# A change to a kernel

A Trainium2 kernel in raw Bass. Each change is traced through the code before it is run; then its result is given, and at the end why.

## The inputs

From the reference program:

~~~python
kernel_name = 'mk_adj_resnorm_d1_adj_r2_5a28fe'
_drawn_inputs = setup_inputs
def setup_inputs(seed: int=0):
    np.random.seed(seed)
    _w = jnp.asarray
    def _rec_inputs():
        import jax
        import jax.numpy as jnp
        _gk = jax.random.key(seed)
        x = 7.22e-05 + 1 * jax.random.normal(jax.random.fold_in(_gk, 1), (128, 128, 512), jnp.float32)
        _a = jax.random.bernoulli(jax.random.fold_in(_gk, 2), 0.125, (128, 128, 128))
        _a = jnp.logical_or(_a, jnp.swapaxes(_a, -1, -2))
        _a = jnp.logical_or(_a, jnp.eye(128, dtype=bool))
        _af = _a.astype(jnp.float32)
        _af = _af * jax.random.uniform(jax.random.fold_in(_gk, 3), (128, 128, 128), jnp.float32, 0.05, 4.42607)
        adj = _af
        return (x, adj)
    x, adj = _rec_inputs()
    def _L0_gnn_setup():
        import jax, jax.numpy as jnp
        import numpy as np
        NUM_HEADS = 16
        key = jax.random.key(seed)
        ks = jax.random.split(key, 7)
        B, N, D = (16, 256, 512)
        return {'x': jax.random.normal(ks[0], (B, N, D), dtype=jnp.float32), 'spatial_encoding': jax.random.normal(ks[1], (B, N, N), dtype=jnp.float32), 'edge_encoding': jax.random.normal(ks[2], (B, N, N), dtype=jnp.float32), 'Wq': jax.random.normal(ks[3], (D, D), dtype=jnp.float32) * D ** (-0.5), 'Wk': jax.random.normal(ks[4], (D, D), dtype=jnp.float32) * D ** (-0.5), 'Wv': jax.random.normal(ks[5], (D, D), dtype=jnp.float32) * D ** (-0.5), 'Wo': jax.random.normal(ks[6], (D, D), dtype=jnp.float32) * D ** (-0.5)}
    _L0_gnn_all = _L0_gnn_setup()
    _L0_gnn_in = {k: v for k, v in _L0_gnn_all.items() if k in ('Wq', 'Wk', 'Wv', 'Wo')}
    del _L0_gnn_all
    return {'x': x, 'adj': adj, 'L0_gnn_Wq': _L0_gnn_in['Wq'], 'L0_gnn_Wk': _L0_gnn_in['Wk'], 'L0_gnn_Wv': _L0_gnn_in['Wv'], 'L0_gnn_Wo': _L0_gnn_in['Wo']}
def setup_inputs(seed=0):
    import zlib
    import numpy as np
    out = dict(_drawn_inputs(seed))
    spreads = {}
    factors = {}
    for name, (base, spread) in spreads.items():
        noise = np.random.default_rng([zlib.crc32(name.encode()), seed]).standard_normal(out[name].shape)
        drawn = base * np.exp(spread * noise) if base else spread * noise
        out[name] = jnp.asarray(drawn.astype(out[name].dtype))
    for name, factor in factors.items():
        out[name] = (out[name] * factor).astype(out[name].dtype)
    return out
~~~

## The kernel

This version passes the check below. Parts that the changes do not touch are left out, as marked.

~~~python
from contextlib import ExitStack
import concourse.bass as bass
from concourse import mybir
F32 = mybir.dt.float32
F32R = mybir.dt.float32r
ALU = mybir.AluOpType
ACT = mybir.ActivationFunctionType
AX = mybir.AxisListType
P = 128
GRAPHS = 128
NODES = 128
D = 512
HEADS = 16
HD = D // HEADS
CH = D // P
TILES = CH
TH = HEADS // TILES
EARLY_TILES = 2
GG = 4
GROUPS = GRAPHS // GG
PHASES = GROUPS * TILES
PAIR = 2
BANKS = 3
SCALE = float(D) ** -0.5
EPS = 1e-5
BIG = 3.0e38
INF = float("inf")
ORDER = "kqvo"
WEIGHT = {"q": 0, "k": 1, "v": 2, "o": 3}
PLAN = [[("k", 1, 0), ("q", 1, 0), ("v", 0, 1), ("v", 1, 1)],
# ... lines 31 to 42 stand in the diff
    if f < 0:
        plan, g = BEFORE, 0
    elif f == 0:
        plan = FIRST_PHASE
    elif f == PHASES:
        plan = AFTER
    elif g == GROUPS - 1:
        plan = LAST_PLAN[t]
    else:
        plan = PLAN[t]
        if g == 0:
            plan = [p for p in plan if p[0] != "o"]
    return [(kind, g + ahead, index) for kind, index, ahead in plan]
def count(kind, g, index):
# ... lines 57 to 67 stand in the diff
    return tile + TILES if g % PAIR and tile < EARLY_TILES else tile
def window_chunk(f):
    g, t = f // TILES, f % TILES
    chunk = {3: (g + 2, 1), 0: (g + 1, 3)}.get(t)
    return chunk if chunk and 2 <= chunk[0] < GROUPS and f < PHASES else None
def late_chunk(f):
    g, t = f // TILES, f % TILES
    chunk = {2: (g + 2, 0), 3: (g + 2, 2)}.get(t)
    return chunk if chunk and 2 <= chunk[0] < GROUPS and f < PHASES else None
def build(nc, xt_d, x_d, adj_d, wq_d, wk_d, wv_d, wo_d, out_d):
    ctx = ExitStack()
    with ctx:
        def sb(name, shape, dt=F32):
            return ctx.enter_context(nc.sbuf_tensor(name, shape, dt))
        def bank(name):
            return ctx.enter_context(nc.psum_tensor(name, [P, 512], F32))
        def sem(name):
            return ctx.enter_context(nc.semaphore(name))
        w_hi = sb("w_hi", [P, 4, CH, D], F32R)
        w_lo = sb("w_lo", [P, 4, CH, D], F32R)
        xt_raw = sb("xt_raw", [P, 2, 512])
        xt_hi = sb("xt_hi", [P, PAIR, CH, 512], F32R)
        xt_lo = sb("xt_lo", [P, PAIR, CH, 512], F32R)
        q_sb = sb("q_sb", [P, 2, 512])
        k_sb = sb("k_sb", [P, 2, 512])
        v_sb = sb("v_sb", [P, PAIR, GG, D])
        x_sb = sb("x_sb", [P, GG, D])
        adj_sb = sb("adj_sb", [P, PAIR, GG, NODES])
        neg_a = sb("neg_a", [P, GG, TH, NODES])
        e_sb = sb("e_sb", [P, GG, TH, NODES])
        e_t = sb("e_t", [P, GG, TH, NODES])
        o_hi = sb("o_hi", [P, TILES + EARLY_TILES, 512], F32R)
        o_lo = sb("o_lo", [P, TILES + EARLY_TILES, 512], F32R)
        ident = sb("ident", [P, P])
        constants = sb("constants", [P, 5])
        ones, eps, minus_half, one_and_half, minus_one = (constants[:, c:c + 1] for c in range(5))
        neg_max = sb("neg_max", [P, GG, TH])
        neg_min = sb("neg_min", [P, GG, TH])
        sums = sb("sums", [P, GG, TH])
        recip = sb("recip", [P, GG, TH])
        abs_max = sb("abs_max", [P, GG, TH])
        nonzero = sb("nonzero", [P, GG, TH])
        r_inv = sb("r_inv", [P, GG, TH])
        ln_stats = sb("ln_stats", [P, 2, 6])
        mean_var = sb("mean_var", [P, GG, 2])
        ln_tmp = sb("ln_tmp", [P, 7])
        rstd = sb("rstd", [P, GG])
        shift = sb("shift", [P, GG])
        ps_w = [bank(f"ps_w{n}") for n in range(BANKS)]
        ps_s = [bank(f"ps_s{h}") for h in range(TH)]
        ps_o = bank("ps_o")
        consts = sem("consts")
        CONSTS = 7
        w_loaded = {(kind, c): sem(f"w{kind}_loaded{c}") for kind in ORDER for c in range(CH)}
        w_hi_done = sem("w_hi_done")
        w_lo_done = sem("w_lo_done")
        wo_lo_done = sem("wo_lo_done")
# ... lines 125 to 130 stand in the diff
        xt0_lo_done = sem("xt0_lo_done")
        xt_lo_done = sem("xt_lo_done")
        made = {kind: sem(f"{kind}_made") for kind in "qkvo"}
        v_copied = sem("v_copied")
        q_copied = sem("q_copied")
        k_copied = sem("k_copied")
        scores_done = sem("scores_done")
        biased = sem("biased")
        min_done = sem("min_done")
        exp_done = sem("exp_done")
        turned = sem("turned")
        turned_copied = sem("turned_copied")
        values_done = sem("values_done")
        abs_done = sem("abs_done")
        nonzero_done = sem("nonzero_done")
        recip_done = sem("recip_done")
        r_done = sem("r_done")
        normalised = sem("normalised")
        o_hi_done = sem("o_hi_done")
        o_lo_done = sem("o_lo_done")
        added = sem("added")
        stats_done = sem("stats_done")
        mean_done = sem("mean_done")
        pool_step = sem("pool_step")
        rstd_done = sem("rstd_done")
        normed = sem("normed")
        stored = sem("stored")
        w_stage = {"k": v_sb[:, 1], "q": e_sb[:, :].rearrange("p a b c -> p a (b c)"),
# ... lines 159 to 169 stand in the diff
            def load_chunk(g, c):
                if g >= GROUPS:
                    return
                if g > 2 or c >= 2:
                    before = CH * g + c - 2
                    sp.wait_ge(xt_hi_done, before + 1)
                    sp.wait_ge(xt_lo_done, before + 1 - CH)
                sp.dma_start(xt_raw[:, c % 2, :], xt_d[g, c]).then_inc(xt_loaded[c % 2], 16)
# ... lines 178 to 184 stand in the diff
                    sp.wait_ge(wo_lo_done, CH)
                else:
                    sp.wait_ge(stored, 16 * GG * g)
# ... lines 188 to 194 stand in the diff
                stage_w("v", c)
            sp.dma_start(adj_sb[:, 0], adj_d[0]).then_inc(adj_loaded[0], 16)
            for c in range(CH):
                stage_chunk(1, c)
            for c in range(CH):
                stage_w("o", c)
            for g in range(GROUPS):
                store(g - 2, 3)
                if g + 1 < GROUPS:
                    if g:
                        sp.wait_ge(biased, GG * TILES * g)
                    sp.dma_start(adj_sb[:, (g + 1) % PAIR], adj_d[g + 1]).then_inc(adj_loaded[(g + 1) % PAIR], 16)
                if g:
# ... lines 208 to 220 stand in the diff
        @block.gpsimd
        def _(pool):
            pool.memset(ident[:, :], 0.0).then_inc(consts, 1)
            pool.memset(ones, 1.0).then_inc(consts, 1)
            pool.memset(eps, EPS).then_inc(consts, 1)
            pool.memset(minus_half, -0.5).then_inc(consts, 1)
            pool.memset(one_and_half, 1.5).then_inc(consts, 1)
            pool.memset(minus_one, -1.0).then_inc(consts, 1)
            pool.wait_ge(consts, 6)
            pool.affine_select(out=ident[:, :], in_=ident[:, :], compare_op=ALU.not_equal, fill=1.0,
                               base=0, pattern=[[-1, P]], channel_multiplier=1).then_inc(consts, 1)
            pool.wait_ge(consts, CONSTS)
            def rest(out, whole, hi):
                return pool.tensor_tensor(out, whole, hi.bitcast(F32), ALU.subtract)
            def chunk_lo(chunk):
                if chunk:
                    g, c = chunk
                    pool.wait_ge(xt_hi_done, CH * g + c + 1)
                    rest(xt_lo[:, g % PAIR, c, :], xt_raw[:, c % 2, :], xt_hi[:, g % PAIR, c, :]).then_inc(xt_lo_done, 1)
            def ln(f, s):
                todo = slots(f)
                if not -len(todo) <= s < len(todo) or todo[s][0] != "o":
                    return
                _, g, i = todo[s]
                n = count("o", g, i)
                ve, minus_mean, y, vy, vyy, half, left = (ln_tmp[:, c:c + 1] for c in range(7))
                def own(c):
# ... lines 248 to 253 stand in the diff
                own(1)
                pool.tensor_tensor(y, ve, minus_half, ALU.pow).then_inc(pool_step, 1)
                own(3)
                pool.tensor_tensor(vy, ve, y, ALU.mult).then_inc(pool_step, 1)
                own(4)
                pool.tensor_tensor(vyy, vy, y, ALU.mult).then_inc(pool_step, 1)
                own(5)
                pool.tensor_tensor(half, vyy, minus_half, ALU.mult).then_inc(pool_step, 1)
                own(6)
                pool.tensor_tensor(left, half, one_and_half, ALU.add).then_inc(pool_step, 1)
                own(7)
                pool.tensor_tensor(rstd[:, i:i + 1], y, left, ALU.mult).then_inc(pool_step, 1)
                own(8)
                pool.tensor_tensor(shift[:, i:i + 1], minus_mean, rstd[:, i:i + 1], ALU.mult).then_inc(rstd_done, 1)
            for c in range(CH):
                pool.wait_ge(xt_hi_done, CH + c + 1)
                rest(xt_lo[:, 1, c, :], xt_stage[1, c], xt_hi[:, 1, c, :]).then_inc(xt_lo_done, 1)
            for c in range(CH):
                pool.wait_ge(w_hi_done, 3 * CH + c + 1)
                rest(w_lo[:, WEIGHT["o"], c, :], w_stage["o"][:, c], w_hi[:, WEIGHT["o"], c, :]).then_inc(wo_lo_done, 1)
            for f in range(PHASES):
                if f:
                    ln(f - 1, -1)
# ... lines 277 to 288 stand in the diff
                    pe.matmul(out, lhs_lo(c), rhs_hi(c), start=(c == 0), stop=False)
                    pe.matmul(out, lhs_hi(c), rhs_lo(c), start=False, stop=False)
                for c in range(chunks):
                    last = pe.matmul(out, lhs_hi(c), rhs_hi(c), start=False, stop=(c == chunks - 1))
                return last
            def wait_bank(u):
                if u >= BANKS:
                    kind, g, index = USES[u - BANKS]
                    n = count(kind, g, index)
                    if kind == "t":
                        pe.wait_ge(turned_copied, n)
                    elif kind == "k":
                        pe.wait_ge(k_copied, n)
                    elif kind == "q":
# ... lines 303 to 311 stand in the diff
                par = g % PAIR
# ... lines 313 to 319 stand in the diff
                else:
                    last = split_product(out, CH, lambda c: o_hi[:, o_slot(g, c), cols],
                                         lambda c: o_lo[:, o_slot(g, c), cols],
# ... lines 323 to 344 stand in the diff
                if f:
                    pe.wait_ge(biased, GG * f)
                slot = f % TILES % 2
                for i in range(GG):
                    nodes = slice(i * NODES, (i + 1) * NODES)
                    for h in range(TH):
                        rows = slice(HD * h, HD * (h + 1))
# ... lines 352 to 380 stand in the diff
                        continue
# ... lines 382 to 393 stand in the diff
                return act.activation(out, in_, ACT.Copy, scale=scale)
            def take(f, s):
                todo = slots(f)
                if not -len(todo) <= s < len(todo) or todo[s][0] == "o":
                    return
                kind, g, index = todo[s]
                in_ = ps_w[USE[kind, g, index] % BANKS][:, :]
                act.wait_ge(made[kind], count(kind, g, index))
                if kind == "v":
                    copy(v_sb[:, g % PAIR, index, :], in_).then_inc(v_copied, 1)
                elif kind == "q":
                    copy(q_sb[:, index % 2, :], in_, SCALE).then_inc(q_copied, 1)
                else:
                    copy(k_sb[:, index % 2, :], in_).then_inc(k_copied, 1)
            def weight_hi(kind):
                for c in range(CH):
                    act.wait_ge(w_loaded[kind, c], 16)
                    copy(w_hi[:, WEIGHT[kind], c, :], w_stage[kind][:, c]).then_inc(w_hi_done, 1)
            def staged_hi(g, c):
                act.wait_ge(xt_staged[g, c], 16)
                copy(xt_hi[:, g, c, :], xt_stage[g, c]).then_inc(xt_hi_done, 1)
            def chunk_hi(chunk):
                if chunk:
                    g, c = chunk
                    if c == 0:
                        act.wait_ge(made["q"], TILES * (g - 1))
                    act.wait_ge(xt_loaded[c % 2], 16 * (2 * (g - 2) + c // 2 + 1))
                    copy(xt_hi[:, g % PAIR, c, :], xt_raw[:, c % 2, :]).then_inc(xt_hi_done, 1)
            def normalise(f, s):
                todo = slots(f)
# ... lines 424 to 430 stand in the diff
                if f:
                    act.wait_ge(turned, count("t", f - 1, i))
                act.wait_ge(biased, count("t", f, i))
                for h in range(TH):
# ... lines 435 to 449 stand in the diff
                if free > 0:
# ... lines 451 to 456 stand in the diff
                copy(w_hi[:, WEIGHT["k"], c, :], w_stage["k"][:, c]).then_inc(w_hi_done, 1)
            weight_hi("q")
            take(-1, 0)
            weight_hi("v")
# ... lines 461 to 471 stand in the diff
                    act.wait_ge(w_lo_done, 2 * CH)
                for i in range(GG):
                    exps(f, i)
                    if f == 0:
                        take(f, i)
                    elif i == 1 and n > 1:
                        take(f, 0)
                    elif i == 3 and n > 2:
                        take(f, 1)
                if f:
                    values_hi(f - 1)
                    normalise(f - 1, -1)
                chunk_hi(late_chunk(f))
                if f == 0:
                    weight_hi("o")
                    for s in range(GG, n - 1):
# ... lines 488 to 497 stand in the diff
        def _(dve):
            def rest(out, whole, hi):
                return dve.tensor_tensor(out, whole, hi.bitcast(F32), ALU.subtract)
            def weight_lo(kind, c):
                dve.wait_ge(w_hi_done, CH * ORDER.index(kind) + c + 1)
                w = WEIGHT[kind]
                rest(w_lo[:, w, c, :], w_stage[kind][:, c], w_hi[:, w, c, :]).then_inc(w_lo_done, 1)
            def double_adj(g):
                dve.wait_ge(adj_loaded[g % PAIR], 16 * (g // PAIR + 1))
                adj = adj_sb[:, g % PAIR].rearrange("p a b -> p (a b)")
                dve.tensor_scalar(adj, adj, 2.0, None, ALU.mult).then_inc(adj_done, 1)
            def values_lo(f):
                g, t = f // TILES, f % TILES
# ... lines 511 to 531 stand in the diff
                g = f // TILES
                dve.wait_ge(scores_done, f + 1)
                dve.wait_ge(adj_done, g + 1)
                if f:
                    dve.wait_ge(exp_done, GG * f)
                    dve.wait_ge(abs_done, f)
                for i in range(GG):
                    for h in range(TH):
                        last = dve.tensor_tensor_reduce(
                            out=neg_a[:, i, h, :], in0=ps_s[h][:, i * NODES:(i + 1) * NODES],
# ... lines 542 to 561 stand in the diff
                if f:
# ... lines 563 to 575 stand in the diff
                for i in range(2 * half, 2 * half + 2):
                    dve.scalar_tensor_tensor(out=e_sb[:, i], in0=e_sb[:, i], scalar=BIG,
                                             in1=r_inv[:, i].unsqueeze(2).to_broadcast([P, TH, NODES]),
                                             op0=ALU.min, op1=ALU.mult).then_inc(normalised, 1)
            for c in range(CH):
                dve.wait_ge(xt_hi_done, c + 1)
                rest(xt_lo[:, 0, c, :], xt_stage[0, c], xt_hi[:, 0, c, :]).then_inc(xt0_lo_done, 1)
                weight_lo("k", c)
            for c in range(CH):
                weight_lo("q", c)
            for c in range(CH):
# ... lines 587 to 612 stand in the diff
    from concourse.bass_utils import run_bass_kernel_spmd
    x, adj = np.asarray(x), np.asarray(adj)
    def turned(w):
        return np.ascontiguousarray(np.asarray(w).T.reshape(CH, P, D).transpose(1, 0, 2))
    xg = x.reshape(GROUPS, GG, NODES, D)
    arrays = {
        "xt": np.ascontiguousarray(xg.reshape(GROUPS, GG * NODES, CH, P).transpose(0, 2, 3, 1)),
        "x": np.ascontiguousarray(xg.transpose(0, 2, 1, 3)),
        "adj": np.ascontiguousarray(adj.reshape(GROUPS, GG, NODES, NODES).transpose(0, 2, 1, 3)),
        "wq": turned(L0_gnn_Wq),
        "wk": turned(L0_gnn_Wk),
        "wv": turned(L0_gnn_Wv),
        "wo": turned(L0_gnn_Wo),
    }
    nc = bacc.Bacc("TRN2", target_bir_lowering=False, num_devices=1)
    aps = [nc.dram_tensor(name, a.shape, F32, kind="ExternalInput").ap() for name, a in arrays.items()]
    out = nc.dram_tensor("out", [GROUPS, NODES, GG, D], F32, kind="ExternalOutput").ap()
# ... lines 630 to 633 left out
~~~

## The check

Each version is built for the chip and then run in the instruction-level simulator with its race detector on. The run must end, and the outputs must be finite and agree with the reference within bounds. A version can fail by a data race, a semaphore race, a deadlock, NaN or inf, wrong values, a read of memory that it has not written, or a refusal by the build. The simulator fills memory that was never written with NaN and refuses most reads of bytes that still belong to an earlier tile. The race detector takes semaphore waits and drains, with what follows from them, as order. Queue order serves between TensorE's matmuls and transposes, except in the row-tile case below; on another engine it does not order a compute instruction's write after an earlier compute instruction's read, whatever the distance. It also counts as data races, when nothing orders them, two engines on one PSUM bank and 32-partition quadrant, reads included; two matmuls from different row tiles of one tiling mode into one bank and quadrant; and two Pool instructions in which different Q7 cores both read or both write the same 16 partitions, the cores being counted from each operand's start partition. A wait on an engine's compute instruction covers its earlier compute instructions. Most reads of SBUF or PSUM bytes last written under another tensor's name are refused, padding included.

## Change 1, to the kernel above

~~~diff
--- before.py
+++ after.py
@@ -31,12 +31,13 @@
         [("k", 2, 0), ("q", 2, 0), ("o", 0, -1), ("o", 1, -1)],
         [("k", 3, 0), ("q", 3, 0), ("o", 2, -1), ("o", 3, -1)],
         [("k", 0, 1), ("q", 0, 1), ("v", 2, 1), ("v", 3, 1)]]
-FIRST_PHASE = [("k", 1, 0), ("q", 1, 0), ("v", 0, 0), ("v", 1, 0), ("v", 2, 0), ("v", 3, 0), ("v", 0, 1), ("v", 1, 1)]
+FIRST_PHASE = [("q", 1, 0), ("v", 0, 0), ("v", 1, 0), ("v", 2, 0), ("v", 3, 0), ("v", 0, 1), ("v", 1, 1)]
 LAST_PLAN = [[("k", 1, 0), ("q", 1, 0), ("k", 2, 0)],
              [("q", 2, 0), ("k", 3, 0), ("q", 3, 0)],
              [("o", 0, -1), ("o", 1, -1)],
              [("o", 2, -1), ("o", 3, -1)]]
-BEFORE = [("k", 0, 0), ("q", 0, 0)]
+BEFORE = [("k", 0, 0), ("q", 0, 0), ("k", 1, 0)]
+LAST = PHASES - 1
 AFTER = [("o", 0, -1), ("o", 1, -1), ("o", 2, -1), ("o", 3, -1)]
 def slots(f):
     g, t = f // TILES, f % TILES
@@ -57,11 +58,12 @@
     return GG * g + index + 1
 def bank_uses():
     uses = list(slots(-1))
-    for f in range(PHASES + 1):
+    for f in range(PHASES):
         if f:
             uses += [("t", f - 1, i) for i in range(GG)]
         uses += slots(f)
-    return uses
+    first, *others = slots(PHASES)
+    return uses + [first, ("b", LAST, 0)] + others
 USES = bank_uses()
 USE = {use: u for u, use in enumerate(USES)}
 def o_slot(g, tile):
@@ -125,6 +127,7 @@
         xt_staged = {(g, c): sem(f"xt_staged{g}{c}") for g in range(PAIR) for c in range(CH)}
         xt_loaded = [sem(f"xt_loaded{n}") for n in range(2)]
         x_loaded = sem("x_loaded")
+        last_x_loaded = sem("last_x_loaded")
         adj_loaded = [sem(f"adj_loaded{n}") for n in range(PAIR)]
         adj_done = sem("adj_done")
         xt_hi_done = sem("xt_hi_done")
@@ -159,11 +162,15 @@
                    "v": v_sb[:, 0], "o": x_sb[:, :, :]}
         xt_stage = {(g, c): buffer[:, c].rearrange("p a b -> p (a b)")
                     for g, buffer in ((0, neg_a), (1, e_t)) for c in range(CH)}
+        def x_row(g, i):
+            return v_sb[:, 1 - g % PAIR, i, :] if g == GROUPS - 1 else x_sb[:, i, :]
+        def turned_bank(f, i):
+            return ps_s[i] if f == LAST else ps_w[USE["t", f, i] % BANKS]
         block = ctx.enter_context(nc.Block())
         @block.sync
         def _(sp):
             def stage_w(kind, c):
-                sp.dma_start(w_stage[kind][:, c], {"q": wq_d, "k": wk_d, "v": wv_d, "o": wo_d}[kind][:, c]
+                sp.dma_start(w_stage[kind][:, c], {"q": wq_d, "v": wv_d, "o": wo_d}[kind][:, c]
                              ).then_inc(w_loaded[kind, c], 16)
             def stage_chunk(g, c):
                 sp.dma_start(xt_stage[g, c], xt_d[g, c]).then_inc(xt_staged[g, c], 16)
@@ -178,7 +185,7 @@
             def store(g, i):
                 if g >= 0:
                     sp.wait_ge(normed, count("o", g, i))
-                    sp.dma_start(out_d[g, :, i, :], x_sb[:, i, :]).then_inc(stored, 16)
+                    sp.dma_start(out_d[g, :, i, :], x_row(g, i)).then_inc(stored, 16)
             def load_x(g):
                 if g == 0:
                     sp.wait_ge(w_hi_done, 4 * CH)
@@ -188,7 +195,6 @@
                 sp.dma_start(x_sb[:, :, :], x_d[g]).then_inc(x_loaded, 16)
             for c in range(CH):
                 stage_chunk(0, c)
-                stage_w("k", c)
             for c in range(CH):
                 stage_w("q", c)
             for c in range(CH):
@@ -208,13 +214,15 @@
                     load_x(g - 1)
                 load_chunk(g + 2, 0)
                 load_chunk(g + 2, 1)
+                if g == GROUPS - 1:
+                    sp.wait_ge(values_done, GG * g)
+                    sp.dma_start(v_sb[:, 1 - g % PAIR], x_d[g]).then_inc(last_x_loaded, 16)
                 store(g - 1, 0)
                 store(g - 1, 1)
                 load_chunk(g + 2, 2)
                 store(g - 1, 2)
                 load_chunk(g + 2, 3)
             store(GROUPS - 2, 3)
-            load_x(GROUPS - 1)
             for i in range(GG):
                 store(GROUPS - 1, i)
             sp.wait_ge(stored, 16 * GRAPHS)
@@ -248,6 +256,8 @@
                     pool.wait_ge(pool_step, 8 * (n - 1) + c)
                 if n > 1:
                     pool.wait_ge(rstd_done, n - 1)
+                if g == GROUPS - 1:
+                    pool.wait_ge(normed, n - GG)
                 pool.wait_ge(mean_done, n)
                 pool.tensor_tensor(ve, mean_var[:, i, 1:2], eps, ALU.add).then_inc(pool_step, 1)
                 pool.tensor_tensor(minus_mean, mean_var[:, i, 0:1], minus_one, ALU.mult).then_inc(pool_step, 1)
@@ -277,12 +287,20 @@
                 chunk_lo(window_chunk(f))
                 chunk_lo(late_chunk(f))
                 ln(f, -2)
-            ln(PHASES - 1, -1)
+            ln(LAST, -1)
             for s in range(GG):
                 ln(PHASES, s)
         @block.tensor
         def _(pe):
-            def split_product(out, chunks, lhs_hi, lhs_lo, rhs_hi, rhs_lo, before=None):
+            def split_product(out, chunks, lhs_hi, lhs_lo, rhs_hi, rhs_lo, before=None, early=None):
+                if before and early:
+                    for c in range(chunks):
+                        early(c)
+                        pe.matmul(out, lhs_hi(c), rhs_hi(c), start=(c == 0), stop=False)
+                        before(c)
+                        pe.matmul(out, lhs_lo(c), rhs_hi(c), start=False, stop=False)
+                        last = pe.matmul(out, lhs_hi(c), rhs_lo(c), start=False, stop=(c == chunks - 1))
+                    return last
                 for c in range(chunks):
                     if before:
                         before(c)
@@ -303,9 +321,11 @@
                         pe.wait_ge(q_copied, n)
                     elif kind == "v":
                         pe.wait_ge(v_copied, n)
+                    elif kind == "o":
+                        pe.wait_ge(added, n)
                     else:
-                        pe.wait_ge(added, n)
-            def weight_product(kind, g, index, before=None):
+                        pe.wait_ge(o_lo_done, PHASES + 1)
+            def weight_product(kind, g, index, before=None, early=None):
                 u = USE[kind, g, index]
                 wait_bank(u)
                 out = ps_w[u % BANKS][:, :]
@@ -313,7 +333,7 @@
                 w, cols = WEIGHT[kind], slice(index * P, (index + 1) * P)
                 if kind in "qk":
                     last = split_product(out, CH, lambda c: w_hi[:, w, c, cols], lambda c: w_lo[:, w, c, cols],
-                                         lambda c: xt_hi[:, par, c, :], lambda c: xt_lo[:, par, c, :], before)
+                                         lambda c: xt_hi[:, par, c, :], lambda c: xt_lo[:, par, c, :], before, early)
                 elif kind == "v":
                     last = split_product(out, CH, lambda c: xt_hi[:, par, c, cols], lambda c: xt_lo[:, par, c, cols],
                                          lambda c: w_hi[:, w, c, :], lambda c: w_lo[:, w, c, :], before)
@@ -323,22 +343,25 @@
                                          lambda c: w_hi[:, w, c, :], lambda c: w_lo[:, w, c, :], before)
                 last.then_inc(made[kind], 1)
             def first_product(kind, index):
+                def early(c):
+                    pe.wait_ge(xt_hi_done, c + 1)
+                    pe.wait_ge(w_hi_done, c + 1)
                 def before(c):
                     if kind == "k":
-                        pe.wait_ge(xt_hi_done, c + 1)
                         pe.wait_ge(xt0_lo_done, c + 1)
                     n = CH * ORDER.index(kind) + c + 1
                     pe.wait_ge(w_hi_done, n)
                     pe.wait_ge(w_lo_done, n)
-                weight_product(kind, 0, index, before if index == 0 else None)
-            def turn(f):
-                for i in range(GG):
-                    u = USE["t", f, i]
-                    wait_bank(u)
-                    pe.wait_ge(normalised, count("t", f, i))
-                    for h in range(TH):
-                        last = pe.transpose(ps_w[u % BANKS][:, h * P:(h + 1) * P], e_sb[:, i, h, :], ident[:, :])
-                    last.then_inc(turned, 1)
+                weight_product(kind, 0, index, before if index == 0 else None, early if kind == "k" else None)
+            def turn(f, i):
+                if f == LAST:
+                    pe.wait_ge(biased, GG * PHASES)
+                else:
+                    wait_bank(USE["t", f, i])
+                pe.wait_ge(normalised, count("t", f, i))
+                for h in range(TH):
+                    last = pe.transpose(turned_bank(f, i)[:, h * P:(h + 1) * P], e_sb[:, i, h, :], ident[:, :])
+                last.then_inc(turned, 1)
             def scores(f):
                 pe.wait_ge(k_copied, f + 1)
                 pe.wait_ge(q_copied, f + 1)
@@ -352,29 +375,38 @@
                         last = pe.matmul(ps_s[h][:, nodes], q_sb[rows, slot, nodes], k_sb[rows, slot, nodes],
                                          start=True, stop=True)
                 last.then_inc(scores_done, 1)
-            def values(f):
+            def values(f, quads, out):
                 g, t = f // TILES, f % TILES
                 if t == 0:
                     pe.wait_ge(v_copied, GG * (g + 1))
                 if f:
                     pe.wait_ge(o_lo_done, f)
-                for i in range(GG):
+                for i in quads:
                     pe.wait_ge(turned_copied, count("t", f, i))
                     for h in range(TH):
                         cols = slice((TH * t + h) * HD, (TH * t + h + 1) * HD)
-                        last = pe.matmul(ps_o[HD * h:HD * (h + 1), i * P:(i + 1) * P],
+                        last = pe.matmul(out[HD * h:HD * (h + 1), i * P:(i + 1) * P],
                                          v_sb[:, g % PAIR, i, cols], e_t[:, i, h, :], start=True, stop=True)
                 last.then_inc(values_done, 1)
+            def output(g, index):
+                if index == 0:
+                    if g == 0:
+                        pe.wait_ge(w_hi_done, 4 * CH)
+                        pe.wait_ge(wo_lo_done, CH)
+                    pe.wait_ge(o_lo_done, TILES * (g + 1))
+                weight_product("o", g, index)
+            pe.wait_ge(consts, CONSTS)
+            for n in range(9):
+                pe.matmul(ps_s[0][:, 0:P], ident[:, :], ident[:, :], start=True, stop=True)
             for kind, _, index in slots(-1):
                 first_product(kind, index)
-            pe.wait_ge(consts, CONSTS)
-            for f in range(PHASES + 1):
-                if f:
-                    turn(f - 1)
-                if f < PHASES:
-                    scores(f)
-                if f:
-                    values(f - 1)
+            for f in range(LAST):
+                if f:
+                    for i in range(GG):
+                        turn(f - 1, i)
+                scores(f)
+                if f:
+                    values(f - 1, range(GG), ps_o)
                 for kind, g, index in slots(f):
                     if g == 0 and kind == "v":
                         first_product(kind, index)
@@ -382,12 +414,29 @@
                     if kind == "v" and index == 0:
                         pe.wait_ge(xt_hi_done, CH * (g + 1))
                         pe.wait_ge(xt_lo_done, CH * g)
-                    if kind == "o" and index == 0:
-                        if g == 0:
-                            pe.wait_ge(w_hi_done, 4 * CH)
-                            pe.wait_ge(wo_lo_done, CH)
-                        pe.wait_ge(o_lo_done, TILES * (g + 1))
-                    weight_product(kind, g, index)
+                    if kind == "o":
+                        output(g, index)
+                    else:
+                        weight_product(kind, g, index)
+            scores(LAST)
+            for i in range(GG):
+                turn(LAST - 1, i)
+            values(LAST - 1, range(GG), ps_o)
+            for _, g, index in slots(LAST):
+                output(g, index)
+            turn(LAST, 0)
+            turn(LAST, 1)
+            values(LAST, (0, 1), ps_o)
+            turn(LAST, 2)
+            turn(LAST, 3)
+            output(GROUPS - 1, 0)
+            u = USE["b", LAST, 0]
+            wait_bank(u)
+            values(LAST, (2, 3), ps_w[u % BANKS])
+            output(GROUPS - 1, 1)
+            pe.wait_ge(o_lo_done, PHASES + 1)
+            output(GROUPS - 1, 2)
+            output(GROUPS - 1, 3)
         @block.scalar
         def _(act):
             def copy(out, in_, scale=1.0):
@@ -424,7 +473,7 @@
                 if -len(todo) <= s < len(todo) and todo[s][0] == "o":
                     _, g, i = todo[s]
                     act.wait_ge(rstd_done, count("o", g, i))
-                    row = x_sb[:, i, :]
+                    row = x_row(g, i)
                     act.activation(row, row, ACT.Identity, scale=rstd[:, i:i + 1],
                                    bias=shift[:, i:i + 1]).then_inc(normed, 1)
             def exps(f, i):
@@ -435,15 +484,13 @@
                     last = act.activation(e_sb[:, i, h, :], neg_a[:, i, h, :], ACT.Exp, scale=-1.0,
                                           bias=neg_max[:, i, h:h + 1], accum_out=sums[:, i, h:h + 1])
                 last.then_inc(exp_done, 1)
-            def turned_out(f):
-                for i in range(GG):
-                    if f:
-                        act.wait_ge(values_done, f)
-                    else:
-                        act.wait_ge(xt_lo_done, CH)
-                    act.wait_ge(turned, count("t", f, i))
-                    copy(e_t[:, i].rearrange("p a b -> p (a b)"), ps_w[USE["t", f, i] % BANKS][:, :]
-                         ).then_inc(turned_copied, 1)
+            def turned_out(f, i):
+                if f:
+                    act.wait_ge(values_done, f)
+                else:
+                    act.wait_ge(xt_lo_done, CH)
+                act.wait_ge(turned, count("t", f, i))
+                copy(e_t[:, i].rearrange("p a b -> p (a b)"), turned_bank(f, i)[:, :]).then_inc(turned_copied, 1)
             def values_hi(f):
                 g, t = f // TILES, f % TILES
                 free = g - 1 if t < EARLY_TILES else g
@@ -451,6 +498,14 @@
                     act.wait_ge(made["o"], GG * free)
                 act.wait_ge(values_done, f + 1)
                 copy(o_hi[:, o_slot(g, t), :], ps_o[:, :]).then_inc(o_hi_done, 1)
+            def values_hi_half(half):
+                cols = slice(2 * P * half, 2 * P * (half + 1))
+                bank = ps_w[USE["b", LAST, 0] % BANKS] if half else ps_o
+                act.wait_ge(made["o"], GG * (GROUPS - 1))
+                act.wait_ge(values_done, PHASES + half)
+                copy(o_hi[:, o_slot(GROUPS - 1, TILES - 1), cols], bank[:, cols]).then_inc(o_hi_done, 1)
+            for c in range(CH):
+                act.dma_start(w_stage["k"][:, c], wk_d[:, c]).then_inc(w_loaded["k", c], 16)
             for c in range(CH):
                 staged_hi(0, c)
                 act.wait_ge(w_loaded["k", c], 16)
@@ -461,11 +516,13 @@
             take(-1, 1)
             for c in range(CH):
                 staged_hi(1, c)
-            for f in range(PHASES):
+            take(-1, 2)
+            for f in range(LAST):
                 n = len(slots(f))
                 if f:
                     take(f - 1, -1)
-                    turned_out(f - 1)
+                    for i in range(GG):
+                        turned_out(f - 1, i)
                     normalise(f - 1, -2)
                 chunk_hi(window_chunk(f))
                 if f == 0:
@@ -488,10 +545,22 @@
                         take(f, s)
                 elif n > 3:
                     take(f, n - 2)
-            turned_out(PHASES - 1)
-            normalise(PHASES - 1, 0)
-            values_hi(PHASES - 1)
-            normalise(PHASES - 1, 1)
+            for i in range(GG):
+                turned_out(LAST - 1, i)
+            exps(LAST, 0)
+            values_hi(LAST - 1)
+            for i in range(1, GG):
+                exps(LAST, i)
+            turned_out(LAST, 0)
+            turned_out(LAST, 1)
+            values_hi_half(0)
+            turned_out(LAST, 2)
+            turned_out(LAST, 3)
+            normalise(LAST - 1, 0)
+            values_hi_half(1)
+            normalise(LAST - 1, 1)
+            normalise(LAST, 0)
+            normalise(LAST, 1)
             for s in range(GG):
                 normalise(PHASES, s)
         @block.vector
@@ -511,21 +580,37 @@
                 slot = o_slot(g, t)
                 dve.wait_ge(o_hi_done, f + 1)
                 rest(o_lo[:, slot, :], ps_o[:, :], o_hi[:, slot, :]).then_inc(o_lo_done, 1)
+            def values_lo_half(half):
+                cols = slice(2 * P * half, 2 * P * (half + 1))
+                bank = ps_w[USE["b", LAST, 0] % BANKS] if half else ps_o
+                slot = o_slot(GROUPS - 1, TILES - 1)
+                dve.wait_ge(o_hi_done, PHASES + half)
+                rest(o_lo[:, slot, cols], bank[:, cols], o_hi[:, slot, cols]).then_inc(o_lo_done, 1)
             def add(f, s):
                 todo = slots(f)
                 if not -len(todo) <= s < len(todo) or todo[s][0] != "o":
                     return
                 kind, g, i = todo[s]
                 n = count(kind, g, i)
-                row = x_sb[:, i, :]
-                if i == 0:
+                row = x_row(g, i)
+                if i == 0 and g == GROUPS - 1:
+                    dve.wait_ge(last_x_loaded, 16)
+                elif i == 0:
                     dve.wait_ge(x_loaded, 16 * (g + 1))
                 dve.wait_ge(made["o"], n)
                 dve.tensor_tensor(row, ps_w[USE[kind, g, i] % BANKS][:, :], row, ALU.add).then_inc(added, 1)
+            def moments(f, s):
+                todo = slots(f)
+                if not -len(todo) <= s < len(todo) or todo[s][0] != "o":
+                    return
+                kind, g, i = todo[s]
+                n = count(kind, g, i)
                 dve.wait_ge(added, n)
                 if n > 2:
                     dve.wait_ge(mean_done, n - 2)
-                dve.bn_stats(ln_stats[:, i % 2], row).then_inc(stats_done, 1)
+                if g == GROUPS - 1:
+                    dve.wait_ge(rstd_done, n - GG)
+                dve.bn_stats(ln_stats[:, i % 2], x_row(g, i)).then_inc(stats_done, 1)
                 dve.wait_ge(stats_done, n)
                 dve.bn_aggr(mean_var[:, i, :], ln_stats[:, i % 2]).then_inc(mean_done, 1)
             def bias(f):
@@ -542,20 +627,23 @@
                             in1=adj_sb[:, g % PAIR, i, :], scale=-1.0, scalar=INF, op0=ALU.add, op1=ALU.min,
                             accum_out=neg_max[:, i, h:h + 1])
                     last.then_inc(biased, 1)
-            def any_nonzero(f):
-                dve.wait_ge(biased, GG * (f + 1))
-                dve.tensor_reduce(neg_min[:, :].rearrange("p a b -> p (a b)"),
-                                  neg_a[:, :].rearrange("p a b c -> p (a b) c"), AX.X, ALU.max).then_inc(min_done, 1)
-            def abs_largest(f):
-                if f:
-                    dve.wait_ge(nonzero_done, f)
-                dve.wait_ge(min_done, f + 1)
-                dve.scalar_tensor_tensor(out=abs_max[:, :], in0=neg_max[:, :], scalar=-1.0, in1=neg_min[:, :],
+            def any_nonzero(quads, n):
+                a, b = quads
+                dve.wait_ge(biased, GG * min(n + 1, PHASES))
+                dve.tensor_reduce(neg_min[:, a:b].rearrange("p a b -> p (a b)"),
+                                  neg_a[:, a:b].rearrange("p a b c -> p (a b) c"), AX.X, ALU.max).then_inc(min_done, 1)
+            def abs_largest(quads, n):
+                a, b = quads
+                f = min(n, LAST)
+                if n:
+                    dve.wait_ge(nonzero_done, n)
+                dve.wait_ge(min_done, n + 1)
+                dve.scalar_tensor_tensor(out=abs_max[:, a:b], in0=neg_max[:, a:b], scalar=-1.0, in1=neg_min[:, a:b],
                                          op0=ALU.mult, op1=ALU.max).then_inc(abs_done, 1)
                 if f:
                     dve.wait_ge(r_done, 2 * f)
-                dve.wait_ge(abs_done, f + 1)
-                dve.tensor_scalar(nonzero[:, :], abs_max[:, :], 0.0, None, ALU.is_gt).then_inc(nonzero_done, 1)
+                dve.wait_ge(abs_done, n + 1)
+                dve.tensor_scalar(nonzero[:, a:b], abs_max[:, a:b], 0.0, None, ALU.is_gt).then_inc(nonzero_done, 1)
             def reciprocals(f, half):
                 n = 2 * f + half
                 two = slice(2 * half, 2 * half + 2)
@@ -563,13 +651,13 @@
                     dve.wait_ge(r_done, n - 1)
                 dve.wait_ge(exp_done, GG * f + 2 * half + 2)
                 dve.reciprocal(recip[:, two], sums[:, two]).then_inc(recip_done, 1)
-            def normalise(f, half):
+            def normalise(f, half, nonzeros):
                 n = 2 * f + half
                 two = slice(2 * half, 2 * half + 2)
                 if f:
                     dve.wait_ge(normalised, GG * (f - 1) + 2 * half + 2)
                 dve.wait_ge(recip_done, n + 1)
-                dve.wait_ge(nonzero_done, f + 1)
+                dve.wait_ge(nonzero_done, nonzeros)
                 dve.scalar_tensor_tensor(out=r_inv[:, two], in0=recip[:, two], scalar=0.0, in1=nonzero[:, two],
                                          op0=ALU.max, op1=ALU.mult).then_inc(r_done, 1)
                 dve.wait_ge(r_done, n + 1)
@@ -587,26 +675,57 @@
                 weight_lo("v", c)
             double_adj(0)
             dve.wait_ge(xt0_lo_done, CH)
-            for f in range(PHASES):
+            every = (0, GG)
+            for f in range(LAST - 1):
                 if f:
                     add(f - 1, -1)
+                    moments(f - 1, -1)
                 if f > 1:
                     values_lo(f - 2)
                 if f % TILES == TILES - 1 and f + 1 < PHASES:
                     double_adj(f // TILES + 1)
                 bias(f)
-                any_nonzero(f)
+                any_nonzero(every, f)
                 reciprocals(f, 0)
-                abs_largest(f)
-                normalise(f, 0)
+                abs_largest(every, f)
+                normalise(f, 0, f + 1)
                 reciprocals(f, 1)
-                normalise(f, 1)
+                normalise(f, 1, f + 1)
                 add(f, -2)
-            add(PHASES - 1, -1)
-            values_lo(PHASES - 2)
-            values_lo(PHASES - 1)
+                moments(f, -2)
+            f = LAST - 1
+            values_lo(f - 2)
+            bias(f)
+            add(f, 0)
+            any_nonzero(every, f)
+            add(f, 1)
+            reciprocals(f, 0)
+            abs_largest(every, f)
+            normalise(f, 0, f + 1)
+            reciprocals(f, 1)
+            normalise(f, 1, f + 1)
+            values_lo(f - 1)
+            bias(LAST)
+            moments(f, 0)
+            moments(f, 1)
+            add(LAST, 0)
+            values_lo(f)
+            any_nonzero((0, 2), LAST)
+            reciprocals(LAST, 0)
+            abs_largest((0, 2), LAST)
+            normalise(LAST, 0, PHASES)
+            add(LAST, 1)
+            any_nonzero((2, 4), PHASES)
+            reciprocals(LAST, 1)
+            abs_largest((2, 4), PHASES)
+            normalise(LAST, 1, PHASES + 1)
+            values_lo_half(0)
+            moments(LAST, 0)
+            moments(LAST, 1)
+            values_lo_half(1)
             for s in range(GG):
                 add(PHASES, s)
+                moments(PHASES, s)
 def kernel(x, adj, L0_gnn_Wq, L0_gnn_Wk, L0_gnn_Wv, L0_gnn_Wo):
     import numpy as np
     import concourse.bacc as bacc
~~~

### Trace

1. The hunks, in order.
 - Plans: ("k",1,0) moves from FIRST_PHASE to BEFORE; `LAST = PHASES - 1` = 127.
 - `bank_uses`: phase 127's turns leave the ps_w ring; ("b",127,0) enters after the first final "o".
 - New semaphore `last_x_loaded`; helpers `x_row` (v_sb half 0 for g = 31) and `turned_bank` (ps_s for f = 127).
 - Sync: wk loads move to the ACT queue; the last x goes into v_sb[:, 0]; `load_x(GROUPS - 1)` is removed.
 - Pool: a `normed` wait in `ln`.
 - TensorE: `early` order, warm-up matmuls on ps_s[0], `turn` and `values` by quads, a new tail.
 - ACT: per-quad `turned_out`, `values_hi_half`, new tail.
 - DVE: `add` split from `moments`, quads in `any_nonzero` and `abs_largest`, new tail.

2. BEFORE now has three uses: k0 in bank 0, q0 in 1, k1 in 2. FIRST_PHASE has seven: q1 is u=3 and waits for `k_copied` 1. `take(-1, 2)` copies k1 into k_sb slot 1 and gives `k_copied` 2. In phase 0, `take(0, 0..3)` takes q1, v0, v1, v2; `range(GG, n - 1)` with n = 7 takes s = 4, 5, and `take(0, -1)` in phase 1 takes s = 6. All seven are taken once. Does k1 read complete operands? `first_product("k", 1)` passes before=None since index is 1, so the `before and early` branch is not taken. Its inputs were awaited by k0 on the same queue through c = 3. That closes.

3. In the k0 branch, `early(c)` waits for xt_hi and w_hi, then hi×hi starts at c=0; `before(c)` waits for the lows. The accumulation has one start and one stop. `w_hi_done` order is k first, and ACT interleaves `staged_hi(0,c)` with k. The wk DMA from ACT writes v_sb[:, 1], first use; `stage_w` is no longer called with "k", so the missing dictionary key is unused.

4. Warm-up: nine matmuls read ident after `consts` 7 and write ps_s[0][:, 0:128]. ident is F32 and is legal for the transposes already. `scores(0)` writes ps_s[0] later on the same TensorE queue from row tile 0. The warm-up uses all rows; the Trainium skill's TensorE page says MATMULs start and complete in program order. Different row tiles of one tiling mode are the danger; a full-array matmul is not another row tile of that mode. `scores` h = 0..3 use separate banks. The k0 product between them also waits on ACT work, but that alone is not an edge from the warm-up. The order rests on the queue, and closes.

5. Ring at the end. For f=126, slots are LAST_PLAN[2] = o0, o1 of g = 30; for 127, o2, o3. `turn(126)` uses t(126,0..3), placed before slots(127) in USES. TensorE does scores(127), turn(126), values(126), output o2,o3: ring order is held. Then slots(128): o0, b, o1, o2, o3. Call the use o2(30)=U, o3(30)=U+1, o0(31)=U+2, b=U+3, o1=U+4, o2=U+5, o3=U+6. b waits on U, `added` n of o2(30) = 123; o1 waits on `added` 124; o2 waits on o0's `added` 125; o3 reuses b and waits for `o_lo_done` 129. U+2 waits on t(126,3) copied, 508. Each is in order.

6. TensorE in the loop ends at f = 126; scores(126) comes after turn(125). scores(127) waits `k_copied` 128 and `q_copied` 128, `biased` 4·127 = 508. k and q of index 3 in LAST_PLAN[1] are at f = 125: slots k3 s=1, q3 s=2, n = 3. In ACT: `i==1 and n>1` takes s=0, `i==3 and n>2` takes s=1, and phase 126 starts with `take(125,-1)`. Good. For f = 126, n = 2: `take(f,0)` returns for "o". Phase 127 would have called `take(126,-1)`, also "o". Nothing is lost.

7. scores(127) now precedes turn(126). DVE order is bias(126), add(126,0), ..., normalise(126), values_lo(125), bias(127). `add(126,0)` waits for made o0(30) = 121, output by TensorE in loop f = 126, after values(125), which needs `o_lo_done` 125 = values_lo(124). In the tail f = 126, `values_lo(f - 2)` is 124, first. The loop ended at f=125 with values_lo(123). Good. o0(30) output needs `o_lo_done` 4·30 = 120: yes. scores(127) needs biased 508, i.e. bias(126). Good.

8. values(126): `o_lo_done` 126 is values_lo(125), before bias(127) on DVE, needing `o_hi_done` 126 = ACT values_hi(125), in loop f=126 after exps(126). bias(127) waits `exp_done` 508, from exps(126,3): yes; `abs_done` 127 from abs_largest(every,126), n=126 gives 127th. Good. `double_adj` is absent from f = 126, 127: it ran at f%4==3 with f+1<128, so 127 was excluded; f=123 made group 31. Good.

9. ACT tail: turned_out(126,i) waits `values_done` 126 = values(125), and `turned`. exps(127,0) writes e_sb[:,0], waits `turned` count(t,126,0) = 505 and `biased` 509. values_hi(126): free = g-1 = 30 as t=2; o_slot(31,2): g odd, tile 2 → 2; `made o` 120, `values_done` 127. turned_out(127,0) waits values_done 127 and turned 509; turn(127,0) waits `biased` 512 and `normalised` 509. ps_s reads by bias(127) are all done by then. Transposes for the four quads go to ps_s[0..3]; no reuse follows.

10. DVE tail against TensorE. turn(127,0) is issued after o2(30), o3(30), which need ring banks: o2(30) = U waits on U-3 = t(126,1) copied; fine. add(127,0) waits made 123. o2(30) sits after values(126), which needs turned_copied 508: ACT copies 126 first. values_lo(126) then needs ACT values_hi(126), which follows exps(127,0) requiring biased 509 given by bias(127). No cycle. moments(126,0): added 121, mean_done 119, ln_stats slot reuse. x_row for g=30 is x_sb, loaded by load_x(30) unchanged; at g = 31 sync calls load_x(30), waiting stored 16·4·30.

11. normalise half 0 of 127: reciprocals(127,0) wait `exp_done` 4·127+2=510; exps 1..3 on ACT do not depend on later events. `abs_largest((0,2),127)`: nonzero_done 127, min_done 128, r_done 254, good. `any_nonzero((2,4),128)` waits biased 512. `abs_largest` n=128: min_done 129, nonzero_done 128, f=127 wait r_done 254; it writes nonzero[2:4], last read by normalise(126,1), r_done 254. Good. normalise(127,1) waits nonzero_done 129. neg_min[0:2] write at n=127: its last read was abs_largest(126), abs_done 127, was that observed? bias(127) waited `abs_done` 127. For [2:4] the same wait serves. abs_max[0:2] is covered by nonzero_done.

12. add(127,1) waits made 124, after which TensorE continues to turn(127,0). o3(30) bank U+1 frees by t(126,2). No cycle. values(127,(0,1)) waits `o_lo_done` 127 = values_lo(126), before normalise on DVE. It waits turned_copied 510, giving values_done 128. values_hi_half(0) waits 128. turned_out(127,2) waits values_done 127 only; e_t[2] was last read by values(126). TensorE turn(127,2) waits normalised 511, before values_lo_half(0) on DVE. Fine.

13. PSUM conflict: values half 0 writes ps_o columns 0:256; half 1 goes to another bank. output o0(31) waits `o_lo_done` 4·32 = 128. With split halves, 128 = values_lo_half(0) (values_lo 0..126 gives 127). o0 reads cols 0:128 of slots 0..3 (+ early slots): half 0 covers cols 0:256. o1 uses 128:256. o2, o3 wait for 129. Good. b's bank: U's add, 123; then values write quads 2,3 with values_done 129; o3 later waits 129.

14. Does DVE reach add for o0(31) without blocking? values_lo_half(1) needs o_hi_done 129, ACT `normalise(LAST-1,0)` precedes values_hi_half(1): it waits rstd_done 121 from Pool. Pool: ln(126,-2) is s=0 n=121: waits mean_done 121, moments(126,0), early. OK; n = 122 comes at `ln(f-1,-1)` in f = 127. ln(127,-2), n=123, has g=30, so no `normed` wait. moments(127,0) comes before values_lo_half(1). `made o` wait for free: 4·31 = 124.

15. mean_var and rstd hazards: is `moments(128,s)` rstd_done n-4 covering mean_var slot i read by Pool; yes. Pool's rstd write at n waits normed n-4, the ACT read of rstd slot i. For n=125 that is normed 121. Earlier groups were protected by load order: x_loaded waits stored. Good.

16. last x: DMA into v_sb[:, 0] at g=31 (1 - 1 = 0). Last readers are group 30's values, phases 120..123, values_done 124 = `GG * g` = 124. Writers of v_sb half 0: group 32 does not exist; for g=30 the plan of v (g+1=31) goes to half 1. Is sync able to reach it early, before `store(g-1,0)`? Yes. Its ACT copies precede values. `add` waits last_x_loaded 16. Shape [P, GG, D] matches. store(31,i) reads x_row after normed. Final stored count is unchanged at 128 stores.

17. Partial semaphore meaning: normed count at 121..128 follows ACT order. `load_x(30)` in the SP order precedes store(30,0); unaffected. moments with i%2 for g=31 waits mean_done n-2. The add/moments split puts add(127,0), i=2, before its moments; no shared scratch. x_sb reads by stats are covered by `added`. Pool column reuse waits rstd_done n-1.

18. ps_s bank hazard for scores: scores(127) writes after biased 508, before turn(126) in ps_w; exps do not read PSUM. neg_a overwritten by bias(127) while any_nonzero(126) reads: abs_done 127 covers min_done. The riskiest access is the second half of phase 127 in recycled bank b, closed by `added` 123 before and `o_lo_done` 129 after. No failing order was found; the forecast is a pass, with some doubt over hidden lines.

Verdict before the run: it passes the check (chance of passing: 77 in 100).

### Result

The version passed the check. It also gave the right result on a Trainium2 chip.

## Why change 1 passed

A near version failed with a semaphore race:

~~~text
SemaphoreRace: DVE (I-32018) waits for semaphore $130 x_loaded >= 496, which can be met by SP (I-792) (incremented it to 496) and also by SP (I-794) (incremented it to 512): on hardware the wait may pass after either.
~~~

From that version to this one:

~~~diff
--- before.py
+++ after.py
@@ -128,4 +128,5 @@
         xt_loaded = [sem(f"xt_loaded{n}") for n in range(2)]
         x_loaded = sem("x_loaded")
+        last_x_loaded = sem("last_x_loaded")
         adj_loaded = [sem(f"adj_loaded{n}") for n in range(PAIR)]
         adj_done = sem("adj_done")
@@ -216,5 +217,5 @@
                 if g == GROUPS - 1:
                     sp.wait_ge(values_done, GG * g)
-                    sp.dma_start(v_sb[:, 1 - g % PAIR], x_d[g]).then_inc(x_loaded, 16)
+                    sp.dma_start(v_sb[:, 1 - g % PAIR], x_d[g]).then_inc(last_x_loaded, 16)
                 store(g - 1, 0)
                 store(g - 1, 1)
@@ -256,4 +257,6 @@
                 if n > 1:
                     pool.wait_ge(rstd_done, n - 1)
+                if g == GROUPS - 1:
+                    pool.wait_ge(normed, n - GG)
                 pool.wait_ge(mean_done, n)
                 pool.tensor_tensor(ve, mean_var[:, i, 1:2], eps, ALU.add).then_inc(pool_step, 1)
@@ -591,5 +594,7 @@
                 n = count(kind, g, i)
                 row = x_row(g, i)
-                if i == 0:
+                if i == 0 and g == GROUPS - 1:
+                    dve.wait_ge(last_x_loaded, 16)
+                elif i == 0:
                     dve.wait_ge(x_loaded, 16 * (g + 1))
                 dve.wait_ge(made["o"], n)
@@ -604,4 +609,6 @@
                 if n > 2:
                     dve.wait_ge(mean_done, n - 2)
+                if g == GROUPS - 1:
+                    dve.wait_ge(rstd_done, n - GG)
                 dve.bn_stats(ln_stats[:, i % 2], x_row(g, i)).then_inc(stats_done, 1)
                 dve.wait_ge(stats_done, n)
~~~

The place most easily broken is the early load of the last group's rows. Under `if g == GROUPS - 1:` the sync queue waits only for `values_done` at `GG * g` = 124, meaning group 30's values are computed, and then loads into `v_sb[:, 1 - g % PAIR]`. That frees the buffer. It says nothing about whether VectorE has passed its wait for group 30's rows.

In the near version this load raised `x_loaded` too. Group 30's load brings the semaphore to 16·31 = 496 and the last load to 512, and the message says that the DVE wait for 496 can be met by I-792 or by I-794. No printed edge makes the second increment follow that wait, or the increments that the wait counts. Before the change, `load_x(GROUPS - 1)` waited through `else: sp.wait_ge(stored, 16 * GG * g)` for the earlier rows to be stored, which put every earlier add first.

The passing version raises `last_x_loaded`, and `add` waits for it at 16 when `g == GROUPS - 1`. Each wait then has one source. The deciding rule is the message's: a wait must not be open to different increments. The Trainium skill's DMA page agrees, asking for one semaphore per in-flight slot, since a later DMA's early engine increments can fill the count.

The trace in hindsight. The forecast was right. Step 16 came nearest: it cleared the buffer with `values_done` 124 and named `last_x_loaded` 16, but never asked why a second semaphore was needed, so the shown fault was only partly examined.

False or incomplete steps:
- Step 4: "The order rests on the queue" is right, but names only one ground. A semaphore path orders it too: `scores(0)` waits for `k_copied` 1, which ScalarE gives after `made["k"]` 1, and that wait on k0's last matmul covers the earlier warm-up.
- Step 7: "needs `o_lo_done` 4·30 = 120". `output` waits for `TILES * (g + 1)` = 124, given by values_lo(123).
- Step 9: "free = g-1 = 30 as t=2" and "`made o` 120". Tile 2 is not below `EARLY_TILES`, so free is 31 and the wait is 124; o3(30) meets it without a cycle.
- Step 13: "slots 0..3 (+ early slots)". Group 31 uses slots 4, 5, 2, 3.

The pass settles the doubt about hidden lines for this build.

To carry over. When a DMA on a counted semaphore is moved earlier behind a different wait, check that the new increment is still ordered after every earlier wait on that semaphore, or after the increments that the wait counts; freeing the destination buffer does not show it.
